# A change to a kernel

A Trainium2 kernel in Tile. Each change is traced through the code before it is run; then its result is given, and at the end why.

## The inputs

The reference program's inputs, by name, type and shape:

~~~text
L0_attn_x: float32 [2, 2048, 256]
L0_attn_Wq: float32 [256, 256]
L0_attn_Wk: float32 [256, 256]
L0_attn_Wv: float32 [256, 256]
L0_attn_Wg: float32 [256, 256]
L0_attn_Wo: float32 [256, 256]
L0_attn_Wb: float32 [256, 16]
L0_attn_Wa: float32 [256, 16]
L0_attn_dt_bias: float32 [16]
L0_attn_A_log: float32 [16]
L0_attn_norm_w: float32 [16]
L0_ffn_w_gate: int32 [768, 256]
L0_ffn_w_up: int32 [768, 256]
L0_ffn_w_down: int32 [256, 768]
L1_attn_Lambda_real: float32 [128]
L1_attn_Lambda_imag: float32 [128]
L1_attn_C_real: float32 [256, 128]
L1_attn_C_imag: float32 [256, 128]
L1_attn_param_D: float32 [256]
L1_attn_gamma: float32 [256]
L1_attn_beta: float32 [256]
L1_ffn_weights: float32 [256, 256]
L1_ffn_scale: float32 [256]
L1_ffn_bias: float32 [256]
~~~

## The kernel

This version passes the check below.

~~~python
import math
from contextlib import ExitStack
import concourse.bass as bass
import concourse.tile as tile
from concourse import mybir
from concourse.masks import make_identity
from concourse._compat import with_exitstack
from concourse.tile_scheduler import get_on_chip_tiles_written_by_instruction
F32 = mybir.dt.float32
F32R = mybir.dt.float32r
F16 = mybir.dt.float16
BF16 = mybir.dt.bfloat16
I32 = mybir.dt.int32
AF = mybir.ActivationFunctionType
ALU = mybir.AluOpType
AX = mybir.AxisListType
PSUM = bass.MemoryType.PSUM
P = 128
NB = 2
T = 2048
D = 256
HID = 768
NH = 16
NI = T // P
XS = 1024.0
WS = 64.0
KS_ = 256.0
OS = 16.0
US = 256.0
EPS = 1e-5
FRAME = "F A C D D D H F W H D F D A C A D F F H D D D C D D D A D F D A B D H D H N D B F F H F H G H K T F K K L K H"
DRAIN = "C D D P D H P W H D P D C P D H D P D D P C D D P D D P D D H P D H P N D H P H H P T H P"
GSB = 2
ATB = 8
LAG = dict(W=4, N=4, H=5, C=2, D=3, T=1, K=0, A=0, B=0, L=-1, F=-2, G=-3)
BANKS = dict(U=[0, 1], O=[2], V=[3], K=[4, 5], C=[6, 7])
P3B = dict(U=[0, 1, 2, 3], D=[4, 5], S=[6, 7], L=[4, 5, 6, 7, 0, 1, 2, 3])
def ap(t, off, dims):
    base = t if isinstance(t, bass.AP) else t[:]
    return bass.AP(tensor=base.tensor, offset=base.offset + off, ap=[list(base.ap[0])] + [list(d) for d in dims])
def order_dep(tc, later, earlier):
    tc.add_manual_dep(later, earlier.name, mybir.DependencyInfo(mybir.DependencyClass.NoSync, mybir.DependencyReason.DATA), reason="order")
def slots_in_program_order(tc):
    seen, last = set(), {}
    for ins in list(tc.nc.cur_bb.bb.instructions):
        for t in get_on_chip_tiles_written_by_instruction(ins):
            if t.name in seen:
                continue
            seen.add(t.name)
            key = (t.owner_uid, t.tag)
            if key in last and last[key] is not ins:
                order_dep(tc, ins, last[key])
            last[key] = ins
def keep_order(tc, engine, start):
    last = None
    for ins in list(tc.nc.cur_bb.bb.instructions)[start:]:
        if ins.engine == engine:
            if last is not None:
                order_dep(tc, ins, last)
            last = ins
@with_exitstack
def tile_macaron(ctx, tc, x_in, Wq, Wk, Wv, Wg, Wo, Wb, Wa, dt_bias, A_log, norm_w,
                 wgT, wuT, wdT, Lr, Li, CrT, CiT, pD, gamma, beta, wsT, scale, bias, out, dbg=None):
    nc = tc.nc
    cst = ctx.enter_context(tc.tile_pool(name="cst", bufs=1))
    dram = ctx.enter_context(tc.tile_pool(name="drm", bufs=1, space=bass.MemoryType.DRAM))
    V, S, G, TE = nc.vector, nc.scalar, nc.gpsimd, nc.tensor
    def pool(name, side):
        c = ExitStack()
        return c, c.enter_context(tc.tile_pool(name=name, bufs=1, side=side, reuse_waits="tile"))
    ff_ctx, ff = pool("ff", "left")
    atA_ctx, atA = pool("atA", "left")
    ini_ctx, ini = pool("ini", "left")
    at_ctx, at = pool("at", "right")
    psp = ctx.enter_context(tc.tile_pool(name="psp", bufs=1, space=PSUM))
    banks, turn = dict(BANKS), {}
    def ps(group, name, dt=F32):
        n = turn.get(group, 0)
        turn[group] = n + 1
        b = banks[group][n % len(banks[group])]
        return psp.tile([P, 512] if dt == F32 else [P, 1024], dt, tag=f"g{b}", name=name)
    def ins_of(r):
        return r.ins if hasattr(r, "ins") else r
    def in_order(insns):
        insns = [ins_of(r) for r in insns]
        for a_, b_ in zip(insns, insns[1:]):
            order_dep(tc, b_, a_)
    def bc_load(pl_, src, n, name):
        t = pl_.tile([P, n], F32, name=name)
        nc.sync.dma_start(t, bass.AP(tensor=src.tensor, offset=src.offset, ap=[[0, P], [1, n]]))
        return t
    def split16(w, sc, hi, lo, eng=None):
        S.activation(hi, w, AF.Copy, bias=0.0, scale=sc)
        if eng is None:
            V.scalar_tensor_tensor(lo, w, sc, hi, op0=ALU.mult, op1=ALU.subtract)
        else:
            assert sc == 1.0
            eng.tensor_tensor(lo, w, hi, op=ALU.subtract)
    def run(*gens):
        gens = list(gens)
        while gens:
            for g in list(gens):
                try:
                    next(g)
                except StopIteration:
                    gens.remove(g)
    def run_piece(g):
        next(g, None)
    xr = x_in.rearrange("b (i p) d -> p i b d", p=P)
    outr = out.rearrange("b (i p) d -> p i b d", p=P)
    x1d = dram.tile([P, NI, 2, D], F32, name="x1d")
    x2d = dram.tile([P, NI, 2, D], F32, name="x2d")
    ident = cst.tile([P, P], F32, name="ident")
    make_identity(nc, ident)
    ident16 = cst.tile([P, P], BF16, name="ident16")
    V.tensor_copy(ident16, ident)
    negh = cst.tile([P, 4], F32, name="negh")
    G.memset(negh, -0.5)
    def ln(pl_, xt, k, name, xn, bufs, s4=False, sc=1.0):
        def small(nm, sh):
            return pl_.tile(sh, F32, tag=nm + k, name=nm + name, bufs=bufs)
        st = small("st", [P, 2, 6])
        mv = small("mv", [P, 2, 2])
        for j in range(2):
            V.bn_stats(st[:, j], xt[:, j])
        for j in range(2):
            V.bn_aggr(mv[:, j], st[:, j])
        va = small("va", [P, 2])
        if s4:
            V.tensor_scalar(va, mv[:, :, 1], 1.0 + EPS, EPS * EPS, op0=ALU.mult, op1=ALU.add)
        else:
            V.tensor_scalar(va, mv[:, :, 1], EPS, 1.0 / (sc * sc), op0=ALU.add, op1=ALU.mult)
        mn = small("mn", [P, 2])
        V.tensor_scalar_mul(mn, mv[:, :, 0], -1.0)
        rs = small("rs", [P, 2])
        G.tensor_tensor(rs, va, negh[:, 0:2], op=ALU.pow)
        nb = small("nb", [P, 2])
        G.tensor_tensor(nb, mn, rs, op=ALU.mult)
        for j in range(2):
            S.activation(xn[:, j], xt[:, j], AF.Identity, bias=nb[:, j:j + 1], scale=rs[:, j:j + 1])
    def ln_T(pl_, xt, k, name, bufs, lo=None, tl_=None):
        xn = pl_.tile([P, 2, D], F32, tag="xn", name=f"xn{name}", bufs=bufs[0])
        ln(pl_, xt, k, name, xn, bufs[0], sc=XS)
        x16 = pl_.tile([P, 2, 2, D], F16, tag="x16", name=f"x16{name}", bufs=bufs[1])
        xT = (tl_ or pl_).tile([P, 2, 2, 2, P], F16, tag="xT" + k, name=f"xT{name}", bufs=bufs[2])
        split16(xn, 1.0, x16[:, :, 0], x16[:, :, 1], lo or V)
        nc.sync.dma_start_transpose(xT.rearrange("p a b c t -> p (a b c) t"), x16.rearrange("p a b c -> p (a b c)"))
        return xT
    def load_x(pl_, src, tag, name, bufs):
        t = pl_.tile([P, 2, D], F32, tag=tag, name=name, bufs=bufs)
        nc.sync.dma_start(t, src)
        return t
    x1, xTs, x3 = {}, {}, {}
    def ffn(pl_, xt, xT, name, bufs, silu, dst):
        hh = []
        for q in range(3):
            def part(w, name_):
                p_ = ps("U", name_)
                for r in range(2):
                    hb = 2 * q + r
                    n = 0
                    for k in range(2):
                        for hl in range(2):
                            TE.matmul(p_[:, r * 256:r * 256 + 256], w[:, k, hb * P:(hb + 1) * P], xT[:, :, hl, k, :], start=(n == 0), stop=(n == 3))
                            n += 1
                return p_
            gs = pl_.tile([P, 512], F32, tag="gs", name=f"gs{name}{q}", bufs=bufs[0])
            pg = part(wg, "pg")
            if silu:
                S.activation(gs, pg, AF.Silu, bias=0.0, scale=1.0 / (127.0 * XS))
            else:
                S.activation(gs, pg, AF.Tanh, bias=0.0, scale=0.5 / (127.0 * XS))
                V.scalar_tensor_tensor(gs, gs, 1.0, pg, op0=ALU.add, op1=ALU.mult)
            yield
            pu = part(wu, "pu")
            V.scalar_tensor_tensor(gs, pu, 0.5 / (127.0 * XS) if silu else 0.25 / (127.0 * XS) / (127.0 * XS), gs, op0=ALU.mult, op1=ALU.mult)
            h = pl_.tile([P, 2, 2, 256], F16, tag="hh", name=f"hh{name}{q}", bufs=bufs[1])
            split16(gs.rearrange("p (r t) -> p r t", r=2), 1.0, h[:, :, 0], h[:, :, 1], G)
            hh.append(h)
            yield
        pd = ps("U", "pd")
        for j in range(2):
            if j:
                yield
            n = 0
            for hb in range(6):
                for hl in range(2):
                    TE.matmul(pd[:, j * D:j * D + D], hh[hb // 2][:, hb % 2, hl, j * P:(j + 1) * P], wd[:, hb], start=(n == 0), stop=(n == 11))
                    n += 1
        xf = xt.rearrange("p b d -> p (b d)")
        V.scalar_tensor_tensor(xf, pd, 1.0 / 127.0, xf, op0=ALU.mult, op1=ALU.add)
        if dst is not None:
            nc.sync.dma_start(dst, xt)
        yield
    def ffn1_ln(i):
        x1[i] = load_x(ff, xr[:, i], "xf", f"xf{i}", 4)
        xTs[i] = ln_T(ff, x1[i], "f", f"f{i}", (1, 2, 3))
        yield
    def ffn1(i):
        return ffn(ff, x1[i], xTs.pop(i), f"a{i}", (GSB, 6), False, x1d[:, i])
    run(ffn1_ln(0))
    wf = []
    for src, k, n in ((wgT, 2, HID), (wuT, 2, HID), (wdT, 6, D)):
        w = cst.tile([P, k, n], F16, name=f"wf{len(wf)}")
        sr = src.rearrange("(k p) n -> p k n", p=P)
        step = HID // n
        for j in range(0, k, step):
            ti = ini.tile([P, step, n], I32, tag="wld", name=f"wi{len(wf)}{j}", bufs=2)
            nc.sync.dma_start(ti, sr[:, j:j + step])
            V.tensor_copy(w[:, j:j + step], ti)
        wf.append(w)
    wg, wu, wd = wf
    run(ffn1_ln(1), ffn1(0))
    NP = 1056
    wp = cst.tile([P, 2, 2, NP], F16, name="wp")
    for k in range(2):
        wt = ini.tile([P, NP], F32, tag="wpl", name=f"wt{k}")
        o = 0
        for src, n in ((Wq, D), (Wk, D), (Wv, D), (Wg, D), (Wb, NH), (Wa, NH)):
            nc.sync.dma_start(wt[:, o:o + n], src[k * P:(k + 1) * P, :])
            o += n
        split16(wt, WS, wp[:, k, 0], wp[:, k, 1])
    nw = cst.tile([P, 1], F32, name="nw")
    for h in range(8):
        nc.sync.dma_start(nw[h * 16:h * 16 + 16], norm_w.rearrange("(n o) -> n o", o=1))
    wo = cst.tile([P, 2, 2, D], F16, name="wo")
    for k in range(2):
        wt = ini.tile([P, NP], F32, tag="wpl", name=f"wot{k}")
        nc.sync.dma_start(wt[:, :D], Wo[k * P:(k + 1) * P, :])
        V.tensor_scalar(wt[:, :D], wt[:, :D], nw, None, op0=ALU.mult)
        split16(wt[:, :D], WS, wo[:, k, 0], wo[:, k, 1])
    dtb = bc_load(cst, dt_bias, NH, "dtb")
    nexA = bc_load(cst, A_log, NH, "nexA")
    S.activation(nexA, nexA, AF.Exp)
    V.tensor_scalar_mul(nexA, nexA, -1.0)
    CH = 32
    NCH = P // CH
    cs = [slice(c * CH, c * CH + CH) for c in range(NCH)]
    tri = cst.tile([P, P], F32, name="tri")
    G.memset(tri, 1.0)
    G.affine_select(tri, tri, pattern=[[1, P]], compare_op=ALU.is_ge, fill=0.0, base=0, channel_multiplier=-1)
    onb = cst.tile([P, P], F32, name="onb")
    G.memset(onb, 0.0)
    ind = cst.tile([P, NCH], F32, name="ind")
    G.memset(ind, 0.0)
    for c in range(NCH):
        if c < NCH - 1:
            G.memset(tri[cs[c], (c + 1) * CH:P], 0.0)
        G.memset(onb[cs[c], cs[c]], 1.0)
        G.memset(ind[cs[c], c:c + 1], 1.0)
    hmask = cst.tile([P, 4, 16], F32, name="hmask")
    hm = hmask.rearrange("p h d -> p (h d)")
    G.memset(hmask, 1.0)
    for o in (0, 64):
        G.affine_select(hmask[o:o + 64], hmask[o:o + 64], pattern=[[-16, 4], [0, 16]], compare_op=ALU.is_ge, fill=0.0, base=0, channel_multiplier=1)
        G.affine_select(hmask[o:o + 64], hmask[o:o + 64], pattern=[[16, 4], [0, 16]], compare_op=ALU.is_ge, fill=0.0, base=15, channel_multiplier=-1)
    hexp = cst.tile([8, 8, 16], F32, name="hexp8")
    G.memset(hexp, 0.0)
    G.affine_select(hexp, hexp, pattern=[[-1, 8], [0, 16]], compare_op=ALU.not_equal, fill=1.0, base=0, channel_multiplier=1)
    hexp = hexp.rearrange("p h d -> p (h d)")
    KD = 124
    statD, rhsD = [], []
    for n in range(2):
        statD.append(cst.tile([P, P], BF16, name=f"statD{n}"))
        rhsD.append(cst.tile([P, NH, CH], BF16, name=f"rhsD{n}"))
    rtmp = ini.tile([P, NH, CH], F32, tag="wpl", name="rtmp", bufs=1)
    G.memset(rtmp, 0.0)
    G.affine_select(rtmp[0:CH], rtmp[0:CH], pattern=[[0, NH], [1, CH]], compare_op=ALU.is_ge, fill=-1e30, base=0, channel_multiplier=-1)
    for pc in range(3):
        G.affine_select(rtmp[64:128], rtmp[64:128], pattern=[[-1, NH], [0, CH]], compare_op=ALU.not_equal, fill=1.0, base=-16 * pc, channel_multiplier=1)
    itmp = ini.tile([P, P], F32, tag="itmp", name="itmp", bufs=1)
    G.memset(itmp, 0.0)
    for c in range(NCH):
        V.tensor_copy(itmp[0:CH, cs[c]], ident[0:CH, 0:CH])
    G.memset(itmp[96:128], -1.0)
    for c in range(NCH):
        G.affine_select(itmp[96:128, cs[c]], itmp[96:128, cs[c]], pattern=[[0, CH]], compare_op=ALU.is_ge, fill=0.0, base=-(16 + 3 * c), channel_multiplier=1)
        G.affine_select(itmp[96:128, cs[c]], itmp[96:128, cs[c]], pattern=[[0, CH]], compare_op=ALU.is_ge, fill=0.0, base=16 + 3 * c + 2, channel_multiplier=-1)
    for n in range(2):
        V.tensor_copy(rhsD[n], rtmp)
        V.tensor_copy(statD[n], itmp)
    kscr = dram.tile([2, P, 256, 2], F16, name="kscr")
    tabd = dram.tile([P, 2 * D + 4], F32, name="tabd")
    tabh = dram.tile([P, 2, 2, P], F16, name="tabh")
    tabw = dram.tile([P, 2, P], F32, name="tabw")
    idx = cst.tile([P, 2], I32, name="idx")
    KSC, VS = 16.0, 256.0
    U = ALU
    def s4_tables(tb):
        jrev = tb.tile([P, P], F32, name="jrev")
        G.memset(jrev, 0.0)
        G.affine_select(jrev, jrev, pattern=[[1, P]], compare_op=ALU.not_equal, fill=1.0, base=-(P - 1), channel_multiplier=1)
        lam = tb.tile([P, 40], F32, name="lam")
        TR = tb.tile([P, 2, 129], F32, name="TR")
        Cp = tb.tile([P, 2 * D + 4], F32, name="Cp0")
        V16 = tb.tile([P, 2, 2, P], F16, name="V160")
        W32 = tb.tile([P, 2, P], F32, name="W320")
        CpT = Cp
        lqr, lqi, lqn = (Cp[:, 2 * D + j:2 * D + j + 1] for j in range(3))
        Cp = Cp[:, 0:2 * D].rearrange("p (a d) -> p a d", a=2)
        pDs = tb.tile([P, 2], F32, name="pDs")
        _nc = [0]
        def col(n=1):
            c = _nc[0]
            _nc[0] += n
            return lam[:, c:c + n]
        LI = col(2)
        nc.sync.dma_start(LI[:, 0:1], Lr.rearrange("(p o) -> p o", o=1))
        nc.sync.dma_start(LI[:, 1:2], Li.rearrange("(p o) -> p o", o=1))
        MAG = 12582912.0
        LN2H, LN2L = 0.693145751953125, 1.42860682030941723212e-6
        def acc_exp(dst, src, n, w):
            k, r, p = w
            V.tensor_scalar(k, src, 1.4426950408889634, -126.0, op0=U.mult, op1=U.max)
            V.tensor_scalar(k, k, 127.0, MAG, op0=U.min, op1=U.add)
            V.tensor_scalar_add(k, k, -MAG)
            V.tensor_scalar_max(r, src, -87.3)
            V.scalar_tensor_tensor(r, k, -LN2H, r, op0=U.mult, op1=U.add)
            V.scalar_tensor_tensor(r, k, -LN2L, r, op0=U.mult, op1=U.add)
            V.tensor_scalar_mul(p, r, 1.0 / 5040.0)
            for f in (720.0, 120.0, 24.0, 6.0, 2.0, 1.0):
                V.scalar_tensor_tensor(p, p, 1.0 / f, r, op0=U.add, op1=U.mult)
            V.tensor_scalar_add(p, p, 1.0)
            V.tensor_scalar(k, k, 127.0, 8388608.0, op0=U.add, op1=U.mult)
            ki = tb.tile([P, n], I32, tag="ki", name="ki", bufs=1)
            V.tensor_copy(ki, k)
            V.tensor_mul(dst, p, ki.bitcast(F32))
        E2 = col(2)
        acc_exp(E2, LI, 2, [col(2), col(2), col(2)])
        a_, th = E2[:, 0:1], E2[:, 1:2]
        na = col()
        V.tensor_scalar_mul(na, a_, -1.0)
        mg = col()
        acc_exp(mg, na, 1, [col(), col(), col()])
        kq, rr, r2, sp, cp, md, om, sg = [col() for _ in range(8)]
        V.tensor_scalar(kq, th, 2.0 / math.pi, MAG, op0=U.mult, op1=U.add)
        V.tensor_scalar_add(kq, kq, -MAG)
        P1, P2, P3 = 1.5703125, 4.837512969970703e-4, 7.549789954891888e-8
        V.scalar_tensor_tensor(rr, kq, -P1, th, op0=U.mult, op1=U.add)
        V.scalar_tensor_tensor(rr, kq, -P2, rr, op0=U.mult, op1=U.add)
        V.scalar_tensor_tensor(rr, kq, -P3, rr, op0=U.mult, op1=U.add)
        V.tensor_mul(r2, rr, rr)
        V.tensor_scalar_mul(sp, r2, 1.0 / 362880.0)
        for f in (-5040.0, 120.0, -6.0):
            V.scalar_tensor_tensor(sp, sp, 1.0 / f, r2, op0=U.add, op1=U.mult)
        V.scalar_tensor_tensor(sp, sp, 1.0, rr, op0=U.add, op1=U.mult)
        V.tensor_scalar_mul(cp, r2, -1.0 / 3628800.0)
        for f in (40320.0, -720.0, 24.0, -2.0):
            V.scalar_tensor_tensor(cp, cp, 1.0 / f, r2, op0=U.add, op1=U.mult)
        V.tensor_scalar_add(cp, cp, 1.0)
        V.tensor_scalar(md, kq, 0.5, -0.25, op0=U.mult, op1=U.add)
        V.tensor_scalar(md, md, MAG, -MAG, op0=U.add, op1=U.add)
        V.tensor_scalar(om, md, 0.5, -0.25, op0=U.mult, op1=U.add)
        V.tensor_scalar(om, om, MAG, -MAG, op0=U.add, op1=U.add)
        V.scalar_tensor_tensor(om, om, -2.0, md, op0=U.mult, op1=U.add)
        V.scalar_tensor_tensor(md, md, -2.0, kq, op0=U.mult, op1=U.add)
        V.tensor_scalar(sg, om, -2.0, 1.0, op0=U.mult, op1=U.add)
        omd = col()
        V.tensor_scalar(omd, md, -1.0, 1.0, op0=U.mult, op1=U.add)
        t1, t2_, sn, cs_ = [col() for _ in range(4)]
        V.tensor_mul(t1, sp, omd)
        V.tensor_mul(t2_, cp, md)
        V.tensor_add(sn, t1, t2_)
        V.tensor_mul(t1, cp, omd)
        V.tensor_mul(t2_, sp, md)
        V.tensor_sub(cs_, t1, t2_)
        for q in (sn, cs_):
            V.tensor_mul(q, q, sg)
        V.memset(TR[:, 0, 0:1], 1.0)
        V.memset(TR[:, 1, 0:1], 0.0)
        V.tensor_mul(TR[:, 0, 1:2], cs_, mg)
        V.tensor_mul(TR[:, 1, 1:2], sn, mg)
        ptmp = tb.tile([P, 64], F32, tag="tb", name="ptmp", bufs=2)
        m = 1
        while m < 128:
            n = m
            mr, mi = TR[:, 0, m:m + 1], TR[:, 1, m:m + 1]
            sr_, si_ = TR[:, 0, 1:1 + n], TR[:, 1, 1:1 + n]
            V.tensor_scalar(ptmp[:, :n], si_, mi, None, op0=U.mult)
            V.scalar_tensor_tensor(TR[:, 0, m + 1:m + 1 + n], sr_, mr, ptmp[:, :n], op0=U.mult, op1=U.subtract)
            V.tensor_scalar(ptmp[:, :n], sr_, mi, None, op0=U.mult)
            V.scalar_tensor_tensor(TR[:, 1, m + 1:m + 1 + n], si_, mr, ptmp[:, :n], op0=U.mult, op1=U.add)
            m *= 2
        V.tensor_copy(lqr, TR[:, 0, 128:129])
        V.tensor_copy(lqi, TR[:, 1, 128:129])
        V.tensor_scalar_mul(lqn, TR[:, 1, 128:129], -1.0)
        V.memset(CpT[:, 2 * D + 3:], 0.0)
        Fr, Fi, den = col(), col(), col()
        l1 = col()
        V.tensor_scalar_add(l1, TR[:, 0, 1:2], -1.0)
        li1 = TR[:, 1, 1:2]
        V.tensor_mul(t1, a_, a_)
        V.tensor_mul(t2_, th, th)
        V.tensor_add(den, t1, t2_)
        V.reciprocal(den, den)
        V.tensor_mul(t1, a_, l1)
        V.tensor_mul(t2_, th, li1)
        V.tensor_sub(Fr, t2_, t1)
        V.tensor_mul(t1, th, l1)
        V.tensor_mul(t2_, a_, li1)
        V.tensor_add(Fi, t1, t2_)
        V.tensor_mul(Fr, Fr, den)
        V.tensor_scalar(Fi, Fi, den, -1.0, op0=U.mult, op1=U.mult)
        Cn = tb.tile([P, 2, D], F32, tag="tb2", name="Cn", bufs=2)
        nc.sync.dma_start(Cn[:, 0], CrT)
        nc.sync.dma_start(Cn[:, 1], CiT)
        ct = tb.tile([P, D], F32, tag="tb2", name="ct", bufs=2)
        V.tensor_scalar(ct[:, :D], Cn[:, 1], Fi, None, op0=U.mult)
        V.scalar_tensor_tensor(Cp[:, 0], Cn[:, 0], Fr, ct[:, :D], op0=U.mult, op1=U.subtract)
        V.tensor_scalar(ct[:, :D], Cn[:, 1], Fr, None, op0=U.mult)
        V.scalar_tensor_tensor(Cp[:, 1], Cn[:, 0], Fi, ct[:, :D], op0=U.mult, op1=U.add)
        V.tensor_scalar_mul(Cn[:, 1], Cp[:, 1], -1.0)
        nc.sync.dma_start(pDs, pD.rearrange("(k p) -> p k", p=P))
        Kr = tb.tile([P, 2, 256, 2], F16, tag="Kr", name="Kr", bufs=1)
        G.memset(Kr, 0.0)
        for hb in range(2):
            pk = ps("U", "pkk")
            TE.matmul(pk[:, :P], Cp[:, 0, hb * P:(hb + 1) * P], TR[:, 0, 0:P], start=True, stop=False)
            TE.matmul(pk[:, :P], Cn[:, 1, hb * P:(hb + 1) * P], TR[:, 1, 0:P], start=False, stop=True)
            k32 = tb.tile([P, P], F32, tag="tb", name=f"k32{hb}", bufs=2)
            V.tensor_copy(k32, pk[:, :P])
            V.tensor_add(k32[:, 0:1], k32[:, 0:1], pDs[:, hb:hb + 1])
            split16(k32, KSC, Kr[:, hb, 127:255, 0], Kr[:, hb, 127:255, 1])
            nc.sync.dma_start(kscr[hb], Kr[:, hb])
        for ri in range(2):
            pk = ps("U", "pkt")
            TE.transpose(pk[:, :P], TR[:, ri, 0:P], ident)
            v32 = tb.tile([P, 2, P], F32, tag="tb", name=f"v32{ri}", bufs=2)
            V.tensor_copy(v32[:, 0], pk[:, :P])
            TE.matmul(pk[:, P:2 * P], jrev, v32[:, 0], start=True, stop=True)
            V.tensor_copy(v32[:, 1], pk[:, P:2 * P])
            split16(v32[:, 1], VS, V16[:, ri, 0], V16[:, ri, 1])
            V.tensor_scalar_mul(W32[:, ri], TR[:, ri, 1:129], 1.0 if ri == 0 else -1.0)
        V.tensor_scalar_mul(CpT[:, 0:2 * D], CpT[:, 0:2 * D], 1.0 / (VS * US))
        nc.sync.dma_start(tabd, CpT)
        nc.sync.dma_start(tabh, V16)
        nc.sync.dma_start(tabw, W32)
    def rsqrt_newton(r, s, tmp, n, eng=V):
        eng.tensor_scalar(r.bitcast(I32), s.bitcast(I32), 1, None, op0=ALU.logical_shift_right)
        eng.tensor_scalar(r.bitcast(I32), r.bitcast(I32), -1.0, float(0x5f3759df), op0=ALU.mult, op1=ALU.add)
        for _ in range(n):
            eng.tensor_tensor(tmp, r, r, op=ALU.mult)
            eng.scalar_tensor_tensor(tmp, tmp, -0.5, s, op0=ALU.mult, op1=ALU.mult)
            eng.scalar_tensor_tensor(r, tmp, 1.5, r, op0=ALU.add, op1=ALU.mult)
    SC = 1.0 / (XS * WS)
    Sst = [None]
    packs = {}
    def bc3(t_, off=0):
        return ap(t_, off, [[16, 2], [1, 16], [0, 16]])
    def attn_L(i):
        packs[i] = ln_T(ff, x1.pop(i), "a", f"t{i}", (1, 2, 2))
        yield
    def attn_A(i):
        nm = f"t{i}"
        xT = packs[i]
        def proj(p_, b, o, n_):
            n = 0
            for k in range(2):
                for hx, hw in ((0, 0), (1, 0), (0, 1)):
                    TE.matmul(p_, xT[:, b, hx, k, :], wp[:, k, hw, o:o + n_], start=(n == 0), stop=(n == 5))
                    n += 1
        pab = ps("U", "pab")
        for b in range(2):
            proj(pab[:, b * 32:b * 32 + 32], b, 1024, 32)
        ab = atA.tile([P, 64], F32, tag="ab", name=f"ab{nm}", bufs=2)
        S.activation(ab, pab[:, 0:64], AF.Copy, bias=0.0, scale=SC)
        qk = atA.tile([P, 2, 2, NH, 16], F32, tag="qk", name=f"qk{nm}", bufs=2)
        ssq = atA.tile([P, 2, 32], F32, tag="ssq", name=f"ssq{nm}", bufs=2)
        def sm(name, n=16):
            return atA.tile([P, 2, n], F32, tag=name, name=f"{name}{nm}", bufs=2)
        abv = ab.rearrange("p (b n) -> p b n", b=2)
        bt = sm("bt")
        S.activation(bt, abv[:, :, 0:16], AF.Exp, bias=0.0, scale=-1.0)
        V.tensor_scalar_add(bt, bt, 1.0)
        V.reciprocal(bt, bt)
        za = sm("za")
        V.tensor_add(za, abv[:, :, 16:32], ap(dtb, 0, [[0, 2], [1, 16]]))
        te = sm("te")
        V.scalar_tensor_tensor(te, za, -1.0, za, op0=ALU.mult, op1=ALU.max)
        S.activation(te, te, AF.Exp, bias=0.0, scale=-1.0)
        tr = sm("tr")
        V.tensor_scalar_add(tr, te, 2.0)
        V.reciprocal(tr, tr)
        V.tensor_mul(te, te, tr)
        t2 = sm("t2")
        V.tensor_mul(t2, te, te)
        pl = sm("pl")
        V.tensor_scalar_mul(pl, t2, 1.0 / 15.0)
        for c_ in (13, 11, 9, 7, 5, 3):
            V.scalar_tensor_tensor(pl, pl, 1.0 / c_, t2, op0=ALU.add, op1=ALU.mult)
        V.scalar_tensor_tensor(pl, pl, 1.0, te, op0=ALU.add, op1=ALU.mult)
        V.tensor_scalar_mul(pl, pl, 2.0)
        V.scalar_tensor_tensor(pl, za, 0.0, pl, op0=ALU.max, op1=ALU.add)
        dec = sm("dec")
        V.tensor_mul(dec, pl, ap(nexA, 0, [[0, 2], [1, 16]]))
        yield
        for b in range(2):
            pqk = ps("U", "pqk")
            proj(pqk, b, 0, 512)
            sq = atA.tile([P, 512], F32, tag="t2", name=f"sq{nm}{b}", bufs=2)
            S.activation(sq, pqk, AF.Square, bias=0.0, scale=SC)
            S.activation(qk[:, b].rearrange("p a h d -> p (a h d)"), pqk, AF.Copy, bias=0.0, scale=SC)
            V.tensor_reduce(ssq[:, b], sq.rearrange("p (h d) -> p h d", d=16), axis=AX.X, op=ALU.add)
            if b == 0:
                yield
        V.tensor_scalar_add(ssq, ssq, 1e-6)
        rn = atA.tile([P, 2, 32], F32, tag="rn", name=f"rn{nm}", bufs=2)
        t64 = atA.tile([P, 2, 32], F32, tag="t64", name=f"t64{nm}", bufs=2)
        rsqrt_newton(rn, ssq, t64, 3)
        V.tensor_scalar_mul(rn[:, :, 0:16], rn[:, :, 0:16], 0.25)
        qkf = qk.rearrange("p b a h d -> p (b a h) d")
        V.tensor_mul(qkf, qkf, ap(rn, 0, [[1, 64], [0, 16]]))
        yield
        gt = at.tile([P, 2, NH, 16], F32, tag="gt", name=f"gt{nm}", bufs=4)
        Bx = at.tile([P, 2, NH, 32], F32, tag="Bx", name=f"Bx{nm}", bufs=3)
        packs[i] = [qk, Bx, gt, bt, dec]
        for b in range(2):
            pvg = ps("U", "pvg")
            proj(pvg, b, 512, 512)
            V.scalar_tensor_tensor(Bx[:, b, :, 0:16], pvg[:, :D].rearrange("p (h d) -> p h d", d=16), SC, ap(bt, b * 16, [[1, 16], [0, 16]]), op0=ALU.mult, op1=ALU.mult)
            gf = gt[:, b].rearrange("p h d -> p (h d)")
            S.activation(gf, pvg[:, D:512], AF.Tanh, bias=0.0, scale=0.5 * SC)
            V.scalar_tensor_tensor(gf, gf, 1.0, pvg[:, D:512], op0=ALU.add, op1=ALU.mult)
            yield
    def attn_B(i):
        nm = f"t{i}"
        qk, Bx, gt, bt, dec = packs[i]
        q_, k_ = qk[:, :, 0], qk[:, :, 1]
        kb = atA.tile([P, 2, NH, 16], F32, tag="t2", name=f"kb{nm}", bufs=2)
        V.tensor_mul(kb, k_, bc3(bt))
        sTs = []
        for b in range(2):
            stk = atA.tile([P, 3, NH, 4, 16], F16, tag="stk", name=f"stk{nm}{b}", bufs=1)
            for n, src in ((0, k_[:, b]), (1, kb[:, b]), (2, q_[:, b])):
                S.activation(ap(stk, n * 1024, [[64, NH], [16 if n else 48, 2], [1, 16]]), ap(src, 0, [[16, NH], [0, 2], [1, 16]]), AF.Copy, bias=0.0, scale=KS_)
                V.scalar_tensor_tensor(stk[:, n, :, 2 if n else 1], src, KS_, stk[:, n, :, 0], op0=ALU.mult, op1=ALU.subtract)
            S.activation(stk[:, 0, :, 2], stk[:, 0, :, 1], AF.Copy)
            S.activation(ap(stk, 1024 + 48, [[64, 2 * NH], [1, 16]]), ap(stk, 1024 + 32, [[64, 2 * NH], [1, 16]]), AF.Copy)
            sT = atA.tile([P, 3, 8, P], F16, tag="skT", name=f"skT{nm}{b}", bufs=2)
            nc.sync.dma_start_transpose(sT.rearrange("p n t i -> p (n t) i"), stk.rearrange("p n h c d -> p (n h c d)"))
            sTs.append(sT)
        pg = ps("K", "pgc")
        df = dec.rearrange("p b h -> p (b h)")
        TE.matmul(pg[:, 0:32], tri, df, start=True, stop=True)
        TE.matmul(pg[:, 32:64], onb, df, start=True, stop=True)
        for n in range(4):
            TE.matmul(pg[0:8, 96 + n * NCH:96 + (n + 1) * NCH], df[:, n * 8:n * 8 + 8], ind, start=True, stop=True)
        gl8 = atA.tile([8, 16], F32, tag="gl8", name=f"gl8{nm}", bufs=2)
        V.tensor_copy(gl8, pg[0:8, 96:112])
        TE.matmul(pg[:, 64:80], hexp, gl8, start=True, stop=True)
        gq = atA.tile([P, 80], F32, tag="gq", name=f"gq{nm}", bufs=2)
        V.tensor_copy(gq, pg[:, 0:80])
        g32 = gq[:, 0:32].rearrange("p (b h) -> p b h", b=2)
        gp = atA.tile([P, 2, 3, 16], BF16, tag="gp", name=f"gp{nm}", bufs=2)
        gr = atA.tile([P, 2, 16], F32, tag="gr", name=f"gr{nm}", bufs=2)
        V.tensor_scalar_mul(gp[:, :, 0], g32, -1.0)
        V.scalar_tensor_tensor(gr, g32, -1.0, gp[:, :, 0], op0=ALU.mult, op1=ALU.subtract)
        V.tensor_copy(gp[:, :, 1], gr)
        V.tensor_sub(gr, gr, gp[:, :, 1])
        V.tensor_copy(gp[:, :, 2], gr)
        ege = at.tile([P, 80], F32, tag="ege", name=f"ege{nm}", bufs=4)
        V.tensor_sub(gq[:, 32:64], gq[:, 32:64], gq[:, 0:32])
        S.activation(ege, gq, AF.Exp)
        yield
        for b in range(2):
            st, rh = statD[b], rhsD[b]
            pt = ps("K", "ptg", BF16)
            TE.transpose(pt[0:48, 0:P], gp[:, b].rearrange("p a h -> p (a h)"), ident16)
            V.tensor_copy(st[64:112, :], pt[0:48, 0:P])
            for c in range(NCH):
                nc.sync.dma_start(rh[112 + 3 * c:115 + 3 * c], st[64:112, cs[c]])
        V.tensor_mul(Bx[:, :, :, 16:32], kb, bc3(ege))
        Kd = at.tile([P, 2, NH, 16], F32, tag="Kd", name=f"Kd{nm}", bufs=3)
        V.tensor_mul(Kd, k_, bc3(ege, 32))
        qb = at.tile([P, 2, NH, 16], F32, tag="qb", name=f"qb{nm}", bufs=2)
        V.tensor_mul(qb, q_, bc3(ege))
        packs[i] = [gt, ege, Bx, Kd, qb, sTs]
        yield
    def attn_K(i):
        nm = f"t{i}"
        gt, ege, Bx, Kd, qb, sTs = packs[i]
        ATs = []
        Pd = at.tile([P, CH, 2, NH], F32, tag="Pd", name=f"Pd{nm}", bufs=1)
        for b in range(2):
            if b:
                yield
            AT = at.tile([P, NH, CH], F32, tag="AT", name=f"AT{nm}{b}", bufs=ATB)
            Dm = atA.tile([P, NH, CH], F32, tag="Dm", name=f"Dm{nm}{b}", bufs=2)
            pd = ps("K", "pdd")
            TE.matmul(pd, statD[b][0:KD], rhsD[b][0:KD], start=True, stop=True)
            S.activation(Dm.rearrange("p h i -> p (h i)"), pd, AF.Exp)
            yield
            pk = [ps("K", "pk0"), ps("K", "pk1")]
            seq = []
            for j in range(NH // 2):
                for n in range(2 * NCH):
                    par, c = n % 2, (n // 2 + n % 2 * 2) % NCH
                    hs = slice(par * 64, par * 64 + 64)
                    seq.append(TE.matmul(ap(pk[par][cs[c]], j * 64, [[CH, 2], [1, CH]]), sTs[b][hs, 0, j, cs[c]], sTs[b][hs, 1:3, j, cs[c]], start=True, stop=True))
            in_order(seq)
            for n in range(2):
                for par in range(2):
                    o_ = ap(Pd, b * NH + par, [[2, 8], [2 * NH, CH]]) if n == 0 else ap(AT, par * CH, [[2 * CH, 8], [1, CH]])
                    V.scalar_tensor_tensor(o_, ap(pk[par], n * CH, [[2 * CH, 8], [1, CH]]),
                                           1.0 / (KS_ * KS_), ap(Dm, par * CH, [[2 * CH, 8], [1, CH]]), op0=ALU.mult, op1=ALU.mult)
            ATs.append(AT)
        Tq = at.tile([P, 32, 32], F32, tag="Tq", name=f"Tq{nm}", bufs=2)
        V.transpose(Tq.rearrange("p i j -> p (i j)"), Pd.rearrange("p i b h -> p (i b h)"))
        packs[i] = [gt, ege, Bx, Kd, qb, ATs, Tq]
        yield
    def attn_T(i):
        nm = f"t{i}"
        gt, ege, Bx, Kd, qb, ATs, Tq = packs[i]
        G.memset(ap(Tq, 0, [[33, 32]]), 1.0)
        tm = at.tile([P, 256], F32, tag="tm", name=f"tm{nm}", bufs=1)
        for j in range(1, 31):
            n = 31 - j
            tv = ap(tm, 0, [[j, n], [1, j]])
            G.tensor_mul(tv, ap(Tq, (j + 1) * 32 + j, [[32, n], [0, j]]), ap(Tq, j * 32, [[0, n], [1, j]]))
            G.tensor_add(Tq[:, j + 1:32, 0:j], Tq[:, j + 1:32, 0:j], tv)
        Tt = at.tile([P, 32, 32], F32, tag="Tt", name=f"Tt{nm}", bufs=1)
        V.transpose(Tt.rearrange("p i j -> p (i j)"), Tq.rearrange("p i j -> p (i j)"))
        packs[i] = [gt, ege, Bx, Kd, qb, ATs, Tt]
        yield
    def attn_C(i):
        nm = f"t{i}"
        gt, ege, Bx, Kd, qb, ATs, Tt = packs.pop(i)
        pz = [ps("C", f"pz{b}") for b in range(2)]
        X = atC.tile([P, 2, 2, NH, 16], F32, tag="X", name=f"X{nm}", bufs=2)
        for b in range(2):
            if b:
                yield
            seq = []
            for h in range(NH):
                for c in range(NCH):
                    seq.append(TE.matmul(pz[b][cs[c], h * 32:h * 32 + 32], Tt[cs[c], :, b * 16 + h], Bx[cs[c], b, h, :], start=True, stop=True, skip_group_check=True))
            in_order(seq)
            S.activation(X[:, :, b].rearrange("p a h e -> p h a e"), pz[b].rearrange("p (h a e) -> p h a e", a=2, e=16), AF.Copy)
        yield
        LT = []
        for b in range(2):
            pt = ps("C", "ptt")
            for hg in range(2):
                TE.transpose(ap(pt, hg * 256, [[64, NCH], [1, CH]]), X[:, 1, b, hg * 8:hg * 8 + 8, :].rearrange("p h d -> p (h d)"), ident)
                TE.transpose(ap(pt, hg * 256 + CH, [[64, NCH], [1, CH]]), qb[:, b, hg * 8:hg * 8 + 8, :].rearrange("p h d -> p (h d)"), ident)
            lt = atC.tile([P, 2, NCH, 64], F32, tag="LT", name=f"LT{nm}{b}", bufs=2)
            S.activation(lt.rearrange("p g c t -> p (g c t)"), pt, AF.Copy)
            LT.append(lt)
        yield
        vn, o_sb = X[:, 0], X[:, 1]
        if Sst[0] is None:
            Sst[0] = atC.tile([P, 4, 64], F32, name="S0")
            G.memset(Sst[0], 0.0)
        So = Sst[0]
        gs_ = [slice(g * 64, g * 64 + 64) for g in range(2)]
        for c in range(NCH):
            pO = ps("O", "pO")
            for n in range(4):
                for g in range(2):
                    if c % 2 == 0:
                        TE.matmul(pO[gs_[g], n * 64:n * 64 + 64], LT[n // 2][gs_[g], n % 2, c], So[gs_[g], n], start=True, stop=True, skip_group_check=True)
                    else:
                        for a, s_ in ((0, Sm), (CH, So)):
                            TE.matmul(pO[g * 64 + a:g * 64 + a + CH, n * 64:n * 64 + 64], LT[n // 2][gs_[g], n % 2, c, a:a + CH], s_[gs_[g], n], start=True, stop=True, skip_group_check=True)
            for g in range(2):
                vg = ap(vn[cs[c]], g * 64, [[128, 4], [1, 64]])
                V.tensor_sub(vg, vg, pO[g * 64:g * 64 + CH, 0:256].rearrange("p (n e) -> p n e", n=4))
            for g in range(2):
                S.activation(ap(o_sb[cs[c]], g * 64, [[128, 4], [1, 64]]), pO[g * 64 + CH:g * 64 + 64, 0:256].rearrange("p (n e) -> p n e", n=4), AF.Copy)
            for n in range(4):
                S.activation(So[:, n], So[:, n], AF.Copy, bias=0.0, scale=ege[:, 64 + n * NCH + c:65 + n * NCH + c])
            yield
            for n in range(4):
                for g in range(2):
                    hh = slice(n % 2 * 8 + g * 4, n % 2 * 8 + g * 4 + 4)
                    TE.matmul(pO[gs_[g], 256 + n * 64:320 + n * 64], Kd[cs[c], n // 2, hh, :].rearrange("p h d -> p (h d)"),
                              vn[cs[c], n // 2, hh, :].rearrange("p h d -> p (h d)"), start=True, stop=True, skip_group_check=True)
            Um = atC.tile([P, 4, 64], F32, tag="Um", name=f"Um{nm}{c}", bufs=1)
            V.tensor_mul(Um, pO[:, 256:512].rearrange("p (n e) -> p n e", n=4), ap(hmask, 0, [[0, 4], [1, 64]]))
            if c % 2 == 0:
                Sm = atC.tile([P, 4, 64], F32, tag="Sm", name=f"Sm{nm}{c}", bufs=1)
                V.tensor_sub(Sm, So, Um)
            V.tensor_add(So, So, Um)
            yield
        pa = ps("V", "pav")
        for b in range(2):
            for h0 in (0, 8):
                if b + h0 > 0:
                    yield
                seq = []
                for h in range(h0, h0 + 8):
                    for c in range(NCH):
                        seq.append(TE.matmul(pa[cs[c], b * 256 + h * 16:b * 256 + h * 16 + 16], ATs[b][cs[c], h, :], vn[cs[c], b, h, :], start=True, stop=True, skip_group_check=True))
                in_order(seq)
        of = o_sb.rearrange("p b h d -> p (b h d)")
        V.tensor_add(of, of, pa)
        yield
        so = atC.tile([P, 2, NH, 16], F32, tag="so", name=f"so{nm}", bufs=1)
        S.activation(so, o_sb, AF.Square)
        sr = atC.tile([P, 32], F32, tag="sr", name=f"sr{nm}", bufs=2)
        V.tensor_reduce(sr, so.rearrange("p b h d -> p (b h) d"), axis=AX.X, op=ALU.add)
        V.tensor_scalar(sr, sr, 1.0 / 16.0, 1e-5, op0=ALU.mult, op1=ALU.add)
        ro = atC.tile([P, 32], F32, tag="ro", name=f"ro{nm}", bufs=2)
        rt = atC.tile([P, 32], F32, tag="rt", name=f"rt{nm}", bufs=2)
        rsqrt_newton(ro, sr, rt, 3)
        V.tensor_mul(o_sb, o_sb, ap(ro, 0, [[16, 2], [1, 16], [0, 16]]))
        of = o_sb.rearrange("p b h d -> p b (h d)")
        G.tensor_tensor(of, of, gt.rearrange("p b h d -> p b (h d)"), op=ALU.mult)
        o16 = atC.tile([P, 2, 2, D], F16, tag="o16", name=f"o16{nm}", bufs=1)
        split16(of, OS * 0.5 * SC, o16[:, :, 0], o16[:, :, 1])
        oT = atC.tile([P, 2, 2, 2, P], F16, tag="oT", name=f"oT{nm}", bufs=1)
        nc.sync.dma_start_transpose(oT.rearrange("p a b c t -> p (a b c) t"), o16.rearrange("p a b n -> p (a b n)"))
        packs[i] = oT
        yield
    def attn_W(i):
        oT = packs.pop(i)
        xt = x3[i] = load_x(ff, x1d[:, i], "xh", f"xh{i}", 3)
        py = ps("U", "pyo")
        for b in range(2):
            n = 0
            for k in range(2):
                for hx, hw in ((0, 0), (1, 0), (0, 1)):
                    TE.matmul(py[:, b * D:b * D + D], oT[:, b, hx, k, :], wo[:, k, hw, :], start=(n == 0), stop=(n == 5))
                    n += 1
        xf = xt.rearrange("p b d -> p (b d)")
        V.scalar_tensor_tensor(xf, py, 1.0 / (OS * WS), xf, op0=ALU.mult, op1=ALU.add)
        yield
    B2 = [[0, 2], [1, D]]
    def ffn2_ln(i):
        xTs[i] = ln_T(ff, x3[i], "f", f"h{i}", (1, 2, 3))
        yield
    def ffn2(i):
        return ffn(ff, x3.pop(i), xTs.pop(i), f"h{i}", (GSB, 6), False, x2d[:, i])
    def sffn(xt, name, grp, pools, bufs, load=None, lo=None):
        pa_, pb_ = pools or (ff, p3)
        if load is not None:
            xt = x3[load] = load_x(p3, x2d[:, load], "xf", f"xs{load}", 4)
        xT = ln_T(pa_, xt, "f", name, bufs, lo=lo, tl_=pb_)
        yield
        pd = ps(grp, "pds")
        for j in range(2):
            o = pd[:, j * D:j * D + D]
            n = 0
            for k in range(2):
                for hl, hw in ((0, 0), (1, 0), (0, 1)):
                    TE.matmul(o, xT[:, j, hl, k, :], ws[:, k, hw], start=(n == 0), stop=False)
                    n += 1
            TE.matmul(o, ones, bia, start=False, stop=True)
        y = pb_.tile([P, 2, D], F32, tag="ys", name=f"sy{name}", bufs=bufs[0])
        yf = y.rearrange("p b d -> p (b d)")
        V.tensor_scalar(yf, pd, 100.0 * XS * WS, -100.0 * XS * WS, op0=ALU.min, op1=ALU.max)
        V.scalar_tensor_tensor(xt, y, 0.5 / (XS * WS), xt, op0=ALU.mult, op1=ALU.add)
        yield
    Zt, done, ready, res = [None], [0], [0], {}
    GI = 4
    x4d = dram.tile([P, NI, 2, D], F32, name="x4d")
    u16d = [dram.tile([2, 2, 64, GI, 2, 2, P], F16, name=f"u16d{n}") for n in range(NI // GI)]
    def s4_inter(i):
        nm = f"s{i}"
        xt = x3.pop(i)
        xf = xt.rearrange("p b d -> p (b d)")
        u = p4.tile([P, 2, D], F32, tag="u", name=f"u{nm}", bufs=1)
        ln(p4, xt, "z", nm, u, 2, s4=True)
        G.tensor_tensor(u, u, ap(gam, 0, B2), op=ALU.mult)
        G.tensor_tensor(u, u, ap(bet, 0, B2), op=ALU.add)
        u16 = p4.tile([P, 2, 2, D], F16, tag="u16", name=f"u16{nm}", bufs=2)
        split16(u, 1.0, u16[:, :, 0], u16[:, :, 1], G)
        for g in range(2):
            for b in range(2):
                nc.sync.dma_start(u16d[i // GI][g, :, :, i % GI, b].rearrange("a s l d -> (a s) l d"), u16[:, b, :, g * P:g * P + P])
        if i % GI == GI - 1 and res:
            gather(i // GI)
        v3 = lambda t_: t_.rearrange("p (b h) -> p b h", b=2)
        Zc = Zt[0]
        if i > 0:
            cb = lambda t_: ap(t_, 0, B2)
            Ys = []
            for ri in range(2):
                Y = p4.tile([P, 512], F32, tag="Y", name=f"Y{nm}{ri}", bufs=2)
                Yt = p4.tile([P, 512], F32, tag="Yt", name=f"Yt{nm}{ri}", bufs=2)
                V.tensor_mul(v3(Y), v3(Zc[:, ri]), cb(Cp[:, 0]))
                G.tensor_tensor(v3(Yt), v3(Zc[:, 1 - ri]), cb(Cp[:, 1]), op=U.mult)
                V.tensor_tensor(Y, Y, Yt, op=U.add if ri else U.subtract)
                Ys.append(Y)
        yield
        if i < NI - 1:
            pzs = [ps("S", "pzs") for _ in range(2)]
            for ri, pz in enumerate(pzs):
                for n, (hv, hu) in enumerate(((0, 0), (1, 0), (0, 1))):
                    TE.matmul(v3(pz), V16[:, ri, hv], u16[:, :, hu, :], start=(n == 0), stop=(n == 2 and (i == 0 or ri == 1)))
                if i > 0 and ri == 0:
                    TE.matmul(pz, dg[:, 0], Zc[:, 0], start=False, stop=False)
                    TE.matmul(pz, dg[:, 1], Zc[:, 1], start=False, stop=True)
            Zn = p4.tile([P, 2, 512], F32, tag="Z", name=f"Z{nm}", bufs=2)
            if i > 0:
                V.scalar_tensor_tensor(Zn[:, 1], Zc[:, 1], lq[:, 0:1], pzs[1], op0=U.mult, op1=U.add)
                V.scalar_tensor_tensor(Zn[:, 1], Zc[:, 0], lq[:, 1:2], Zn[:, 1], op0=U.mult, op1=U.add)
            else:
                S.activation(Zn[:, 1], pzs[1], AF.Copy)
            S.activation(Zn[:, 0], pzs[0], AF.Copy)
            Zt[0] = Zn
        yield
        if i > 0:
            py = ps("S", "pys")
            for ri in range(2):
                TE.matmul(py, W32[:, ri], Ys[ri], start=(ri == 0), stop=(ri == 1))
            V.tensor_add(xf, xf, py)
        nc.sync.dma_start(res["xo"][:, 2 * i:2 * i + 2] if res else x4d[:, i], xt)
        done[0] = i + 1
        yield
    def gather(q):
        for hf in range(2):
            G.indirect_dma_start(out=res["u16a"][:, hf, q * GI:q * GI + GI].rearrange("p i b l d -> p (i b l d)"), out_offset=None,
                                 in_=u16d[q].rearrange("g a s i b l d -> (g a s) (i b l d)"),
                                 in_offset=bass.IndirectOffsetOnAxis(ap=idx[:, hf:hf + 1], axis=0))
    def inter():
        for s in range(NI + 2):
            gens = []
            if s < NI:
                while s >= ready[0]:
                    yield
                gens.append(sffn(None, f"p{s}", "D", None, (1, 2, 2), s))
            if 0 <= s - 2:
                gens.append(s4_inter(s - 2))
            while gens:
                for g in list(gens):
                    if next(g, gens) is gens:
                        gens.remove(g)
                    else:
                        yield
    ini_ctx.close()
    tb_ctx, tb = pool("tb", "left")
    run(attn_L(0), ffn1_ln(2))
    run(ffn1(1))
    STAGE = dict(W=attn_W, C=attn_C, D=attn_C, T=attn_T, K=attn_K, A=attn_A, B=attn_B, L=attn_L, F=ffn1, G=ffn1_ln, N=ffn2_ln, H=ffn2)
    going = {}
    def open_res():
        atC_ctx.close()
        at_ctx.close()
        c, tl = pool("tl", "right")
        xo = tl.tile([P, 2 * NI, D], F32, name="xo")
        u16a = tl.tile([P, 2, NI, 2, 2, P], F16, name="u16a")
        for i in range(0, done[0], 4):
            n = min(4, done[0] - i)
            nc.sync.dma_start(xo[:, 2 * i:2 * (i + n)], x4d[:, i:i + n].rearrange("p i b d -> p (i b) d"))
        G.iota(idx, pattern=[[64, 2]], base=63, channel_multiplier=-1)
        V.tensor_scalar_add(idx[64:128], idx[64:128], 192)
        res.update(xo=xo, u16a=u16a, ctx=c)
        for q in range(done[0] // GI):
            gather(q)
    for s in range(NI + LAG["H"]):
        if s == 2:
            tb_ctx.close()
            atC_ctx, atC = pool("atC", "right")
        if s == NI:
            atA_ctx.close()
            p3_ctx, p3 = pool("p3", "left")
            p4_ctx, p4 = pool("p4", "left")
            ws = p3.tile([P, 2, 2, D], F16, name="ws")
            tmp = p4.tile([P, 512], F32, tag="Y", name="setup0", bufs=2)
            scl, bf = tmp[:, 0:D], tmp[:, D:2 * D]
            nc.sync.dma_start(scl, bass.AP(tensor=scale.tensor, offset=scale.offset, ap=[[0, P], [1, D]]))
            wts = p4.tile([P, 512], F32, tag="Yt", name="setup1", bufs=2)
            for k in range(2):
                wt = wts[:, k * D:k * D + D]
                nc.sync.dma_start(wt, wsT[k * P:(k + 1) * P, :])
                V.tensor_scalar(wt, wt, 0.0, 2.0, op0=ALU.is_ge, op1=ALU.mult)
                V.scalar_tensor_tensor(wt, wt, -1.0, scl, op0=ALU.add, op1=ALU.mult)
                split16(wt, WS, ws[:, k, 0], ws[:, k, 1])
            ones = p3.tile([P, P], F16, name="ones")
            G.memset(ones, XS)
            bia = p3.tile([P, D], F16, name="bia")
            G.memset(bia, 0.0)
            nc.sync.dma_start(bf[0:1], bass.AP(tensor=bias.tensor, offset=bias.offset, ap=[[0, 1], [1, D]]))
            V.tensor_scalar_mul(bf[0:1], bf[0:1], WS)
            for r in (0, 32, 64):
                V.tensor_copy(bia[r:r + 1], bf[0:1])
                V.tensor_sub(bf[0:1], bf[0:1], bia[r:r + 1])
            gam = bc_load(p4, gamma, D, "gam")
            bet = bc_load(p4, beta, D, "bet")
            V.tensor_scalar_mul(gam, gam, US)
            V.tensor_scalar_mul(bet, bet, US)
            Cp = p4.tile([P, 2 * D + 4], F32, name="Cp")
            nc.sync.dma_start(Cp, tabd)
            V16 = p4.tile([P, 2, 2, P], F16, name="V16")
            nc.sync.dma_start(V16, tabh)
            W32 = p4.tile([P, 2, P], F32, name="W32")
            nc.sync.dma_start(W32, tabw)
            lq = Cp[:, 2 * D:2 * D + 3]
            dg = p4.tile([P, 2, P], F32, name="dg")
            for j in range(2):
                V.tensor_scalar(dg[:, j], ident, lq[:, 2 * j:2 * j + 1], None, op0=ALU.mult)
            Cp = Cp[:, 0:2 * D].rearrange("p (a d) -> p a d", a=2)
            p3g = inter()
            banks.update(D=[0, 1], S=[4, 5])
        if s == NI + LAG["W"]:
            banks.update(S=[5, 6, 7])
            open_res()
        ready[0] = max(0, s - LAG["H"])
        for k in (FRAME if s < NI else DRAIN).split():
            if k == "P":
                run_piece(p3g)
                continue
            i = s - LAG[k]
            if 0 <= i < NI:
                fn = STAGE[k]
                if (fn, i) not in going:
                    going[fn, i] = fn(i)
                run_piece(going[fn, i])
        if s == 0:
            s4_tables(tb)
    ready[0] = NI
    banks.update(P3B)
    run(p3g)
    xo, u16a = res["xo"], res["u16a"]
    tl_ctx, tl = pool("toe", "right")
    NC_ = 8
    for hs in range(P // NC_):
        tp = tl.tile([P, NC_, P, 2], F16, tag="toep", name=f"tp{hs}", bufs=6)
        for g in range(2):
            nc.sync.dma_start(tp[g * 64:g * 64 + 64].rearrange("p c t l -> p c (t l)"), bass.AP(tensor=kscr.tensor, offset=kscr[g, hs * NC_, 64].offset, ap=[[2, 64], [512, NC_], [1, 256]]))
        pys = [ps("U", f"pyi{g}") for g in range(2)]
        seq = []
        for c in range(NC_):
            for n, (ht, hu) in enumerate(((0, 0), (1, 0), (0, 1))):
                for g in range(2):
                    gs_ = slice(g * 64, g * 64 + 64)
                    seq.append(TE.matmul(ap(pys[g], c * 64, [[32, 2], [1, 32]]), tp[gs_, c, :, ht], ap(u16a[gs_], hu * P + hs * NC_ + c, [[NI * 4 * P, 2], [2 * P, 32]]), start=(n == 0), stop=(n == 2)))
        in_order(seq)
        for g, py in enumerate(pys):
            for hf in range(2):
                ro, ri_ = (slice(0, P), slice(0, P)) if hf == 0 else (slice(64, P), slice(0, 64))
                h0 = g * P + hs * NC_
                xv = ap(xo[ro], h0, [[D, 32], [1, NC_]])
                V.scalar_tensor_tensor(xv, ap(py[ri_], hf * 32, [[1, 32], [64, NC_]]), 1.0 / (KSC * US), xv, op0=U.mult, op1=U.add)
    tl_ctx.close()
    tq_ctx, tq = pool("tq", "right")
    def last(i):
        xi = xo[:, 2 * i:2 * i + 2]
        yield from sffn(xi, f"q{i}", "L", (tq, tq), (2, 4, 3), lo=G)
        nc.sync.dma_start(outr[:, i], xi)
    for i in range(0, NI, 2):
        run(last(i), last(i + 1))
    tq_ctx.close()
    res["ctx"].close()
    p4_ctx.close()
    p3_ctx.close()
    ff_ctx.close()
    slots_in_program_order(tc)
_INS = ['L0_attn_x', 'L0_attn_Wq', 'L0_attn_Wk', 'L0_attn_Wv', 'L0_attn_Wg', 'L0_attn_Wo', 'L0_attn_Wb', 'L0_attn_Wa',
        'L0_attn_dt_bias', 'L0_attn_A_log', 'L0_attn_norm_w', 'L0_ffn_w_gate', 'L0_ffn_w_up', 'L0_ffn_w_down',
        'L1_attn_Lambda_real', 'L1_attn_Lambda_imag', 'L1_attn_C_real', 'L1_attn_C_imag', 'L1_attn_param_D',
        'L1_attn_gamma', 'L1_attn_beta', 'L1_ffn_weights', 'L1_ffn_scale', 'L1_ffn_bias']
_TRANSPOSED = {'L0_ffn_w_gate', 'L0_ffn_w_up', 'L0_ffn_w_down', 'L1_attn_C_real', 'L1_attn_C_imag', 'L1_ffn_weights'}
_OUTS = [((2, 2048, 256), 'float32')]
def kernel(**inputs):
    import numpy as _np
    import concourse.bacc as _bacc
    import concourse.tile as _tile
    from concourse import mybir as _mybir
    from concourse.bass_utils import run_bass_kernel_spmd as _run
    nc = _bacc.Bacc("TRN2", target_bir_lowering=False, num_devices=1)
    arrays, args = {}, []
    for name in _INS:
        a = _np.asarray(inputs[name])
        if name in _TRANSPOSED:
            a = a.T
        a = _np.ascontiguousarray(a)
        arrays[f"in_{name}_dram"] = a
        args.append(nc.dram_tensor(f"in_{name}_dram", a.shape, _mybir.dt.from_np(a.dtype), kind="ExternalInput").ap())
    for i, (shape, dtype) in enumerate(_OUTS):
        dt = _mybir.dt.from_np(_np.dtype(dtype))
        args.append(nc.dram_tensor(f"out_{i}_dram", shape, dt, kind="ExternalOutput").ap())
    with _tile.TileContext(nc, schedule_with_timeline_sim=True) as tc:
        tile_macaron(tc, *args)
    r = _run(nc, [arrays], core_ids=[0])
    return r.results[0]["out_0_dram"]
~~~

## The check

Each version is built for the chip and then run in the instruction-level simulator with its race detector on. The run must end, and the outputs must be finite and agree with the reference within bounds. A version can fail by a data race, a semaphore race, a deadlock, NaN or inf, wrong values, a read of memory that it has not written, or a refusal by the build. The simulator fills memory that was never written with NaN and refuses most reads of bytes that still belong to an earlier tile. Tile gives a tile its slot at its first write; tiles of one tag take their slots in the order in which the code first writes them, while other ready work may be reordered; a deadlock over slots is found when the kernel is built. The race detector takes semaphore waits and drains, with what follows from them, as order. Queue order serves between TensorE's matmuls and transposes, except in the row-tile case below; on another engine it does not order a compute instruction's write after an earlier compute instruction's read, whatever the distance. It also counts as data races, when nothing orders them, two engines on one PSUM bank and 32-partition quadrant, reads included; two matmuls from different row tiles of one tiling mode into one bank and quadrant; and two Pool instructions in which different Q7 cores both read or both write the same 16 partitions, the cores being counted from each operand's start partition. A wait on an engine's compute instruction covers its earlier compute instructions. Most reads of SBUF or PSUM bytes last written under another tensor's name are refused, padding included.

## Change 1, to the kernel above

~~~diff
--- before.py
+++ after.py
@@ -751,7 +751,7 @@
         V.tensor_scalar(yf, pd, 100.0 * XS * WS, -100.0 * XS * WS, op0=ALU.min, op1=ALU.max)
         V.scalar_tensor_tensor(xt, y, 0.5 / (XS * WS), xt, op0=ALU.mult, op1=ALU.add)
         yield
-    Zt, done, ready, res = [None], [0], [0], {}
+    Zt, done, udone, ready, res = [None], [0], [0], [0], {}
     GI = 4
     x4d = dram.tile([P, NI, 2, D], F32, name="x4d")
     u16d = [dram.tile([2, 2, 64, GI, 2, 2, P], F16, name=f"u16d{n}") for n in range(NI // GI)]
@@ -763,13 +763,15 @@
         ln(p4, xt, "z", nm, u, 2, s4=True)
         G.tensor_tensor(u, u, ap(gam, 0, B2), op=ALU.mult)
         G.tensor_tensor(u, u, ap(bet, 0, B2), op=ALU.add)
-        u16 = p4.tile([P, 2, 2, D], F16, tag="u16", name=f"u16{nm}", bufs=2)
+        u16 = p4.tile([P, 2, 2, D], F16, tag="u16", name=f"u16{nm}", bufs=3)
         split16(u, 1.0, u16[:, :, 0], u16[:, :, 1], G)
         for g in range(2):
             for b in range(2):
                 nc.sync.dma_start(u16d[i // GI][g, :, :, i % GI, b].rearrange("a s l d -> (a s) l d"), u16[:, b, :, g * P:g * P + P])
+        udone[0] = i + 1
         if i % GI == GI - 1 and res:
             gather(i // GI)
+        yield
         v3 = lambda t_: t_.rearrange("p (b h) -> p b h", b=2)
         Zc = Zt[0]
         if i > 0:
@@ -814,6 +816,7 @@
                                  in_=u16d[q].rearrange("g a s i b l d -> (g a s) (i b l d)"),
                                  in_offset=bass.IndirectOffsetOnAxis(ap=idx[:, hf:hf + 1], axis=0))
     def inter():
+        s4s = {}
         for s in range(NI + 2):
             gens = []
             if s < NI:
@@ -821,7 +824,11 @@
                     yield
                 gens.append(sffn(None, f"p{s}", "D", None, (1, 2, 2), s))
             if 0 <= s - 2:
-                gens.append(s4_inter(s - 2))
+                gens.append(s4s.pop(s - 2))
+            if 0 <= s - 1 < NI:
+                s4s[s - 1] = s4_inter(s - 1)
+                next(s4s[s - 1])
+                yield
             while gens:
                 for g in list(gens):
                     if next(g, gens) is gens:
@@ -846,7 +853,7 @@
         G.iota(idx, pattern=[[64, 2]], base=63, channel_multiplier=-1)
         V.tensor_scalar_add(idx[64:128], idx[64:128], 192)
         res.update(xo=xo, u16a=u16a, ctx=c)
-        for q in range(done[0] // GI):
+        for q in range(udone[0] // GI):
             gather(q)
     for s in range(NI + LAG["H"]):
         if s == 2:
@@ -916,7 +923,7 @@
     tl_ctx, tl = pool("toe", "right")
     NC_ = 8
     for hs in range(P // NC_):
-        tp = tl.tile([P, NC_, P, 2], F16, tag="toep", name=f"tp{hs}", bufs=6)
+        tp = tl.tile([P, NC_, P, 2], F16, tag="toep", name=f"tp{hs}", bufs=5)
         for g in range(2):
             nc.sync.dma_start(tp[g * 64:g * 64 + 64].rearrange("p c t l -> p c (t l)"), bass.AP(tensor=kscr.tensor, offset=kscr[g, hs * NC_, 64].offset, ap=[[2, 64], [512, NC_], [1, 256]]))
         pys = [ps("U", f"pyi{g}") for g in range(2)]
~~~

### Trace

1. Hunks in order.
   - State: a new list `udone`.
   - `s4_inter`: tag `u16` goes from 2 to 3 slots. `udone[0] = i + 1` is set after the `u16d` stores. A new `yield` separates the norm and stores from the `Y`/`Yt` work.
   - `inter`: a dict `s4s`. The first piece of `s4_inter(s-1)` is issued in trip s, and its remainder in trip s+1.
   - `open_res`: the gather count comes from `udone` in place of `done`.
   - Toeplitz tail: tag `toep` goes from 6 to 5 slots.

2. Trips of `inter`.
   - s=0: `sffn(p0)` only, since `0 <= s - 1` is false.
   - s=1: `gens=[sffn 1]`. `s4s[0]` is created and advanced once.
   - s=2: `s4s.pop(0)` joins `gens`, then `s4s[1]` is started.
   - s=9: pop 7, start 8, run sffn 9.
   - s=16: no sffn; pop 14, start 15.
   - s=17: pop 15; `s - 1 = 16 < NI` is false.

   Every pop finds its key and nothing is left over. `next(s4s[s-1])` has no default, but the generator always reaches its new first `yield`.

3. Does the early piece find its input? `xt = x3.pop(i)` in trip i+1 needs `x3[i]`, which `sffn(..., load)` sets in trip i. `while gens` exhausts `sffn(i)` in that trip, including `V.scalar_tensor_tensor(xt, y, ...)`. So `ln(p4, xt, "z", ...)` is emitted after the last write of xt, and Tile tracks that read after write. The later `V.tensor_add(xf, xf, py)` follows the norm reads in code, so the write after read is tracked too.

4. Slots of the loaded x tile: p3 tag `xf` has 4. In trip s the live ones are s (just loaded), s-1 (normed) and s-2 (until its store). Three are live of four, so the load never waits on a tile that is finished later in code.

5. Slots of `u16`. In trip s, u16(s-1) is written first, then the matmuls `TE.matmul(v3(pz), V16[:, ri, hv], u16[:, :, hu, :]...)` read u16(s-2). Two are live, three slots. Tile u16(s) is first written in trip s+1, after the last reader of u16(s-2). `u` has one slot, and all its uses (two G multiplies/adds and `split16`) lie inside one piece. The `z` statistics also stay inside one piece.

6. Is `Zc` stale? `Zc = Zt[0]` now follows the new `yield`, so it is evaluated in trip i+2. `Zt[0] = Zn` of i-1 was set in trip i+1, whose `gens` were exhausted. `Zc` is therefore Z of i-1, as the recurrence needs. Had that line stayed before the yield, it would have held Z of i-2; it does not. `Ys` are allocated, used and finished inside one trip, so two `Y` slots and two `Yt` slots suffice.

7. Gathers: missed, doubled or early? `udone[0] = i + 1` and `if i % GI == GI - 1 and res` lie in one piece, and `open_res` runs from the main loop between pieces.
   - If group q was complete before `open_res`, `range(udone[0] // GI)` covers it and the generator saw an empty `res`.
   - If it completes later, the generator gathers it.

   Each group is gathered once. With the old `done`, a group stored but not yet finished would be skipped; the hunk covers that. `idx` is written by `G.iota` and `V.tensor_scalar_add` before either gather in code. All four blocks of `u16d[q]` are stored before the gather and `u16d` is a Tile DRAM tile, so the semaphore that the Trainium skill demands between a DMA write and a dependent DMA read (DMA page) comes from Tile.

8. `x4d` against `xo`: the branch `res["xo"] ... if res else x4d` and `done[0] = i + 1` still share one piece. `open_res` copies exactly `done[0]` blocks and later ones go to `xo`. `done` lagging `udone` does not matter here.

9. Pacing. A full trip yields 2 times from sffn, 1 for the early piece and 3 for the rest: 6 against 5 before. DRAIN has about 17 P entries, so by s=20 about 11 trips are done. `while s >= ready[0]` keeps the load of `x2d[:, s]` behind its H stage, and `run(p3g)` finishes the rest after `ready[0] = NI`. Only the moment changes.

10. PSUM. The new piece uses none. Moved alignments can put an sffn `pds` right before or after ffn's `pd` on bank 0 or 1. Can that lock? The second half of `pd` needs only `hh` and `wd`, and its evacuation needs no new tile; these may be scheduled ahead of the waiting `pds`. `pzs` and `pys` are consumed within their pieces. S=[4,5] meets K only for s<16, and [5,6,7] begins at s=20, after the last C at 17. No cycle forms.

11. Space in bytes per partition, small tiles rounded to 32. cst 25088; ff 47552; p3 17152; p4 30176 before, 32224 now (u16 +2048). Left side: 119968 before, 122016 now.
    - Drain: `at` 65792 + `atC` 22272 = 88064; total 210080.
    - Toeplitz: `tl` 65536 + 5×4096 = 86016; total 208032. Before, with 6, it was 210080.
    - Tail `tq`: (2+4+3+2)×2048 = 22528 plus 448 statistics, with 65536; total 210528.

    The Trainium skill's SBUF page leaves about 208 KiB = 212992 bytes after the descriptor scratch. The largest total leaves 2464. It is 448 above the old peak of 210080, so a small uncertainty about further reserves remains.

12. `toep` with 5 slots: trip hs=5 reuses slot 0, whose last reads are the matmuls of hs=0, earlier in code. This affects overlap only.

13. Engine legality: no new operation or operand shape. The moved Pool instructions span all 128 partitions from partition 0, so the same Q7 core serves each partition in neighbours. Cross-engine order comes from Tile's semaphores.

14. Weighing: the riskiest moved access is `Zc = Zt[0]`, closed by its place after the new `yield` and by `while gens` finishing s4(i-1) first. Next is the gather count, closed by `udone` being set in the same piece as the test. The space margin in `tq` is the only residue. The forecast is a pass.

Verdict before the run: it passes the check (chance of passing: 88 in 100).

### Result

The version passed the check.

## Why change 1 passed

A near version read memory that it had not written, or went out of bounds:

~~~text
RuntimeError: Attempt to read data for sbuf tensor u16a_18983 (id: 1753) accessed memory that's potentially conflicting with
  - ATt120_13019 (line 587, id: 1174)
  - Tqt14_15323 (line 607, id: 1347)
  - ATt150_16070 (line 587, id: 1408)
  - ATt151_16209 (line 587, id: 1412)
  - Tqt15_16284 (line 607, 
~~~

From that version to this one:

~~~diff
--- before.py
+++ after.py
@@ -752,5 +752,5 @@
         V.scalar_tensor_tensor(xt, y, 0.5 / (XS * WS), xt, op0=ALU.mult, op1=ALU.add)
         yield
-    Zt, done, ready, res = [None], [0], [0], {}
+    Zt, done, udone, ready, res = [None], [0], [0], [0], {}
     GI = 4
     x4d = dram.tile([P, NI, 2, D], F32, name="x4d")
@@ -769,4 +769,5 @@
             for b in range(2):
                 nc.sync.dma_start(u16d[i // GI][g, :, :, i % GI, b].rearrange("a s l d -> (a s) l d"), u16[:, b, :, g * P:g * P + P])
+        udone[0] = i + 1
         if i % GI == GI - 1 and res:
             gather(i // GI)
@@ -853,5 +854,5 @@
         V.tensor_scalar_add(idx[64:128], idx[64:128], 192)
         res.update(xo=xo, u16a=u16a, ctx=c)
-        for q in range(done[0] // GI):
+        for q in range(udone[0] // GI):
             gather(q)
     for s in range(NI + LAG["H"]):
~~~

The risk is the group bookkeeping around `open_res`. The new `yield` lets a block's `u16d` stores run one trip before `done[0] = i + 1`.

A group whose last block is stored while `res` is empty is not gathered by `if i % GI == GI - 1 and res:`, so `open_res` must collect it. `udone[0] = i + 1` stands beside the stores, in the same piece as that test, and `for q in range(udone[0] // GI):` uses it. Each group is gathered once.

By hand, DRAIN has 13 `P`, so 52 pieces run before `open_res`. Trips 0 to 8 use 2 + 3 + 7×6 = 47, leaving trip 9 one piece short. Then `done[0]` is 7 and `udone[0]` is 9. The near version's `done[0] // GI` is 1, so likely group 1 (blocks 4 to 7), already stored, was never gathered. The printed message fits: a read of `u16a` met bytes of `ATt120` and `Tqt14`, tiles of the closed `at` pool under the new `tl` pool. Which group was missing is not printed.

The rule comes from the check: most reads of SBUF or PSUM bytes last written under another tensor's name are refused. Before the split, stores and `done` were also apart, but the last piece came in the same trip.

On a chip. No chip run of this version is shown, and a pass in the simulator leaves that open.

The trace in hindsight. The forecast was right. Step 7 decided it: it named the stored but unfinished group that `done` would skip, and the near run shows that fault.

Step 9 is false where it says "about 17 P entries" and "about 11 trips are done": DRAIN has 13, giving 52 pieces, so nine trips (0 to 8) are complete and trip 9 lacks one piece. The conclusion on pacing does not rest on this.

The pass settles the space doubt of step 11 and the bank cycle asked about in step 10 for this build.

To carry over. When a generator is split so that its stores run ahead of its completion counter, check that every later catch-up loop counts the stores it depends on, at the exact piece where the mode switches.
